# A change to a kernel

A Trainium2 kernel in raw Bass. Each change is traced through the code before it is run; then its result is given, and at the end why.

## The inputs

The reference program's inputs, by name, type and shape:

~~~text
L0_attn_x: float32 [4, 512, 512]
L0_attn_wq: float32 [512, 4096]
L0_attn_wk: float32 [512, 1024]
L0_attn_wv: float32 [512, 1024]
L0_attn_wo: float32 [4096, 512]
L0_ffn_weight: float32 [512, 512]
L0_ffn_scale_param: float32 [512]
L0_c: float32 [4, 512]
L0_wmod: float32 [512, 3072]
L1_attn_Wq: float32 [512, 512]
L1_attn_bq: float32 [512]
L1_attn_Wk: float32 [512, 512]
L1_attn_bk: float32 [512]
L1_attn_Wv: float32 [512, 512]
L1_attn_bv: float32 [512]
L1_attn_Wo: float32 [512, 512]
L1_attn_bo: float32 [512]
L1_ffn_route_w: float32 [8, 512]
L1_ffn_A: float32 [8, 16, 512]
L1_ffn_Bw: float32 [8, 512, 16]
L1_c: float32 [4, 512]
L1_wmod: float32 [512, 3072]
~~~

## The kernel

This version passes the check below. Parts that the changes do not touch are left out, as marked.

~~~python
from contextlib import ExitStack
import numpy as np
import concourse.bass as bass
from concourse import mybir
F32 = mybir.dt.float32
F32R = mybir.dt.float32r
BF16 = mybir.dt.bfloat16
I32 = mybir.dt.int32
ALU = mybir.AluOpType
ACT = mybir.ActivationFunctionType
AX = mybir.AxisListType
P = 128
B, T, D = 4, 512, 512
KT = D // P
HB = 2
NT = HB * T // P
TT = T // P
G, R0, HD = 8, 4, 128
# ... lines 19 to 26 left out
LANES = 32
# ... lines 28 to 49 left out
    def sb(self, name, shape, dt=F32):
        return self.ctx.enter_context(self.nc.sbuf_tensor(f"{self.name}_{name}", shape, dt))
    def ps(self, name, shape):
        return self.ctx.enter_context(self.nc.psum_tensor(f"{self.name}_{name}", shape, F32))
    def sem(self, name):
        s = self.ctx.enter_context(self.nc.semaphore(f"{self.name}_{name}", num=FIRST_SEM + len(self.sems)))
        self.sems.append(s.num)
        return s
# ... lines 58 to 65 left out
        sb = lambda n, s, dt=F32: ctx.enter_context(nc.sbuf_tensor(f"{n}{half}", s, dt))
# ... lines 67 to 82 left out
        sb = lambda n, s, dt=F32: ctx.enter_context(nc.sbuf_tensor(f"{n}{half}", s, dt))
# ... lines 84 to 107 left out
        sb = lambda n, s, dt=F32: ctx.enter_context(nc.sbuf_tensor(f"{n}{half}", s, dt))
# ... lines 109 to 118 left out
        sb = lambda n, s, dt=F32: ctx.enter_context(nc.sbuf_tensor(f"{n}{half}", s, dt))
# ... lines 120 to 132 left out
        sb = lambda n, s, dt=F32: ctx.enter_context(nc.sbuf_tensor(f"{n}{half}", s, dt))
        self.a, self.half = a, half
# ... lines 135 to 138 left out
        for which, gate in ((2, self.ga), (3, self.gb)):
# ... lines 140 to 144 left out
def load_gates(eng, held, a, which, half, sem):
    for b in range(HB):
        eng.dma_start(held.gate[:, b, :], a["gates"][which, half * HB + b:half * HB + b + 1, :].to_broadcast([P, D])).then_inc(sem, 16)
    eng.wait_ge(sem, 16 * HB)
class GroupWeights:
    def __init__(self, ctx, nc, a, half):
        sb = lambda n, s, dt=F32: ctx.enter_context(nc.sbuf_tensor(f"{n}{half}", s, dt))
# ... lines 152 to 156 left out
        self.oh, self.ol = sb("woh", [P, R0, D], F32R), sb("wol", [P, R0, D], F32R)
# ... lines 158 to 174 left out
    def split_lo(self, what, i, engine=None):
# ... lines 176 to 178 left out
def stage_first(nc, held, a, half, weights):
    with Stage(nc, f"ln{half}") as st:
        x, y, hh, hl = held.x, held.y, held.hh, held.hl
# ... lines 182 to 186 left out
        pT = [st.ps(f"pT{i}", [P, T]) for i in range(HB * KT)]
# ... lines 188 to 208 left out
        with nc.Block() as block:
# ... lines 210 to 238 left out
            def _(dve):
# ... lines 240 to 244 left out
                def normalise(b, count):
# ... lines 246 to 263 left out
                    for j in tiles:
                        nc.vector.tensor_scalar(xn[:, j, :], x[:, j, :], mv[:, j, 0:1], rstd[:, j:j + 1],
                                                ALU.subtract, ALU.mult).then_inc(xn_done, 1)
                if half == 0:
# ... lines 268 to 278 left out
                    for ci in range(2):
                        nc.vector.tensor_scalar(held.modT[:, 0, ci], summed[:, ci], float(ci), None, ALU.add).then_inc(mod_done, 1)
# ... lines 281 to 286 left out
                for k in range(KT):
                    dve.wait_ge(act_hi, KT + k + 1)
                    nc.vector.tensor_tensor(hl[:, k, T:2 * T], hf[:, KT + k, :], hh[:, k, T:2 * T].bitcast(F32),
                                            ALU.subtract).then_inc(dve_lo, 1)
            @block.tensor
            def _(pe):
                def turn(b):
                    for j in range(TT):
                        pe.wait_ge(xn_done, b * TT + j + 1)
                        for k in range(KT):
                            mm = pe.transpose(pT[b * KT + k][:, j * P:(j + 1) * P], xn[:, b * TT + j, k * P:(k + 1) * P],
                                              held.ident)
                    mm.then_inc(turned, 1)
                if half == 0:
                    pe.wait_ge(ident_in, 16)
                    pe.wait_ge(silu_done, 1)
                    for i in range(2):
                        pe.wait_ge(wm_in[i], 16)
                        for k in range(KT):
                            mm = pe.matmul(pM[i][k * LANES:(k + 1) * LANES, :], held.silu[:, k, 0, :], wm[i][:, k, :], start=True, stop=True)
                        mm.then_inc(mod_full, 1)
                turn(0)
                if half == 0:
                    for i in range(2):
                        pe.wait_ge(mod_kept, i + 1)
                        for m in range(KT):
                            mm = pe.matmul(summed[:, i, m], kept[i][:, m * P:(m + 1) * P], held.pick, start=True, stop=True)
                        mm.then_inc(mod_summed, 1)
# ... lines 315 to 317 left out
            def _(act):
# ... lines 319 to 325 left out
                def weight_his():
                    act.wait_ge(w_in, 32)
                    for what, i in FIRST_PARTS:
                        weights.split_hi(what, i).then_inc(split_hi, 1)
                if half:
                    weight_his()
                if half == 0:
                    for i in range(2):
                        act.wait_ge(mod_full, i + 1)
                        nc.scalar.copy(kept[i][:], pM[i][:]).then_inc(mod_kept, 1)
                for b in range(HB):
# ... lines 337 to 339 left out
                    for k in range(KT):
                        i = b * KT + k
                        nc.scalar.activation(hf[:, i, :], pT[i][:], ACT.Identity,
                                             bias=held.modh[:, 0, 0, k, b:b + 1],
                                             scale=held.modh[:, 0, 1, k, b:b + 1]).then_inc(scaled, 1)
                    for k in range(KT):
                        act.wait_ge(scaled, b * KT + k + 1)
                        nc.scalar.copy(hh[:, k, b * T:(b + 1) * T], hf[:, b * KT + k, :]).then_inc(act_hi, 1)
                    if half == 0 and b == 0:
                        weight_his()
GB = 8
UNITS = GB * HB
NH = UNITS * R0
KEYS_AT = [None] + [R0 * (u - 1) + (u > 1) for u in range(1, UNITS)]
VALUES_AT = [None] + [R0 * (u - 1) + 2 for u in range(1, UNITS)]
STEP_KINDS = [[(kind, at.index(n)) for kind, at in (("K", KEYS_AT), ("V", VALUES_AT)) if n in at]
              + [("Q", n + 2)] * (n + 2 < NH) for n in range(NH)]
STEP_KINDS[0].reverse()
PROJ = [("K", 0), ("Q", 0), ("V", 0), ("Q", 1)] + [p for step in STEP_KINDS for p in step]
STEP_PROJ = [[PROJ.index(p) for p in step] for step in STEP_KINDS]
ROPE = [e for e, (kind, _) in enumerate(PROJ) if kind != "V"]
S_AT = [(1, 0), (0, 0), (1, P), (2, 0)]
S_OF = [[1], [0, 2], [3]]
# ... lines 363 to 372 stand in the diff
    for i in range(R0):
        at[i // 2].append(("o", i, 0, None))
    for gr in range(GB - 1):
        n0 = 2 * R0 * gr
        used = lambda kind, i: PROJ.index((kind, i))
        at[n0 + 2].append(("kv", 0, gr + 1, used("K", 2 * gr + 1)))
        at[n0 + 3].append(("kv", 1, gr + 1, used("V", 2 * gr + 1)))
        for i in range(R0):
            at[n0 + 3 + i if i < 3 else n0 + 6].append(("q", i, gr + 1, used("Q", n0 + R0 + i)))
        for i in range(R0):
            at[n0 + 8 + i].append(("o", i, gr + 1, 4 * (4 * gr + 2 + i // 2) + 3))
    return at
SPLITS = weight_splits()
SPLIT_LIST = [s for step in SPLITS for s in step]
LATER = [(0, 2), (0, 5), (1, 2), (1, 5), (0, 3), (0, 4), (1, 0), (1, 1), (1, 3), (1, 4)]
NGATE = 4
LATER_AT = 55
STEP_OF = [0] * 4 + [n for n, step in enumerate(STEP_PROJ) for e in step]
# ... lines 391 to 410 stand in the diff
        pj = st.ps("pj", [P, T])
# ... lines 412 to 417 stand in the diff
        v_out, v_turned, v_hi, v_lo = st.sem("v_out"), st.sem("v_turned"), st.sem("v_hi"), st.sem("v_lo")
        sined, roped, rope_hi, rope_lo = st.sem("sined"), st.sem("roped"), st.sem("rope_hi"), st.sem("rope_lo")
        s_full, max_done, exp_done = st.sem("s_full"), st.sem("max_done"), st.sem("exp_done")
        recip, normed = st.sem("recip"), st.sem("normed")
        pt_full, pt_hi, pt_lo = st.sem("pt_full"), st.sem("pt_hi"), st.sem("pt_lo")
# ... lines 423 to 429 stand in the diff
        sign_in, scale_step = st.sem("sign_in"), st.sem("scale_step")
        rows_out, gate_in = st.sem("rows_out"), st.sem("gate_in")
        later = LATER if half == 0 else []
        if later:
# ... lines 434 to 440 left out
        bank = [pj] * len(PROJ)
        bank[1], bank[2], bank[4] = pO, pW, pW
        NTILES = NH // 2 * TT
        first_gated, first_new, first_stat, newton = (st.sem(n) for n in ("first_gated", "first_new", "first_stat", "newton"))
        stats = st.sb("stats", [P, TT, 6])
        var, half_var, step = (st.sb(n, [P, TT]) for n in ("var", "half_var", "step"))
# ... lines 447 to 457 stand in the diff
            @block.sync
            def _(sp):
# ... lines 460 to 467 stand in the diff
                    wts.load_qkv(sp, qkv_in, i + 1)
# ... lines 469 to 474 stand in the diff
                        sp.dma_start(wts.raw_o[:], a["w_sign"].rearrange("(k p) n -> p k n", p=P)).then_inc(sign_in, 16)
                    if j:
                        sp.wait_ge(chunk_full, j)
                    sp.dma_start(wts.raw_q[:], a["wmod0" if l == 0 else "wmod1"][:, c * D:(c + 1) * D].rearrange("(k p) n -> p k n", p=P)
                                 ).then_inc(chunk_in, 16)
                    if j == 7:
                        sp.wait_ge(rows_out, 16)
                        load_gates(sp, held, a, 0, half, gate_in)
                    if j == 6:
                        sp.wait_ge(gate_left, 1)
                        sp.dma_start(a["gates"].rearrange("g b (m p) -> (g b m) p", p=P), grow).then_inc(rows_out, 16)
                if later:
                    sp.wait_ge(scale_step, 3)
# ... lines 488 to 493 stand in the diff
                    kind, i = PROJ[e]
                    if kind == "V":
                        pe.wait_ge(v_out, i + 1)
                    else:
                        pe.wait_ge(cosed, ROPE.index(e) + 1)
                def project(e):
                    kind, i = PROJ[e]
                    before = [f for f in range(e) if bank[f] is bank[e]]
                    if before:
                        free(before[-1])
                    if later and STEP_OF[e] > LATER_AT:
                        pe.wait_ge(chunk_kept, STEP_OF[e] - LATER_AT)
                    u = i // R0 if kind == "Q" else i
                    b, group = u % HB, u // HB
                    if group:
                        pe.wait_ge(w_lo, split_no(*(("q", i % R0) if kind == "Q" else ("kv", int(kind == "V"))), group))
                    t = slice(b * T, (b + 1) * T)
                    n = 0
                    for k in range(KT):
                        if kind == "Q":
                            c = slice((i % R0) * HD, (i % R0 + 1) * HD)
# ... lines 515 to 518 left out
                        for wp, hp in ((wh, hh), (wh, hl), (wl, hh)):
                            mm = pe.matmul(bank[e][:], wp, hp[:, k, t], start=(n == 0), stop=(n == 3 * KT - 1))
                            n += 1
                    mm.then_inc(proj_full, 1)
                def turn_values(u):
                    pe.wait_ge(v_out, u + 1)
                    if u:
                        pe.wait_ge(pt_lo, 3 * (R0 * u - 2) + 2)
                    for j in range(TT):
                        mm = pe.transpose(pT[1][:, j * P:(j + 1) * P], vt[:, j * P:(j + 1) * P], held.ident)
                    mm.then_inc(v_turned, 1)
                def scores(n):
                    u, r = n // R0, n % 2
                    q, k = PROJ.index(("Q", n)), PROJ.index(("K", u))
                    def part(i, parts):
                        s, c = S_AT[i]
                        t, wide = slice(i * P, (i + 1) * P), max((i + 1) * P, NARROW)
                        for m in parts:
                            qp, kp = ((qh, kh), (qh, kl), (ql, kh))[m]
                            mm = pe.matmul(pS[s][:, c:c + wide], qp[r][:, t], kp[u % 2][:, 0:wide], start=(m == 0), stop=(m == 2))
                        return mm
                    def drained(s):
                        if n:
                            pe.wait_ge(max_done, 4 * (n - 1) + S_MAXES[s])
                    pe.wait_ge(rope_hi, ROPE.index(q) + 1)
                    pe.wait_ge(rope_lo, ROPE.index(k) + 1)
                    drained(0)
                    part(1, (0, 1))
                    drained(1)
                    part(0, (0, 1))
                    pe.wait_ge(rope_lo, ROPE.index(q) + 1)
                    part(1, (2,)).then_inc(s_full, 1)
# ... lines 551 to 556 stand in the diff
                        if k == 0 and later and n > LATER_AT + 1:
                            pe.wait_ge(chunk_left, n - LATER_AT - 1)
                        if 3 * n + k >= 2:
                            pe.wait_ge(pt_lo, 3 * n + k - (1 if k == 0 else 2) if k < 2 else 3 * n + 1)
                        if k == 1 and n % R0 == R0 - 1 and n + 1 < NH:
                            pe.wait_ge(v_lo, n // R0 + 2)
                        if k == 1 and n == 0:
                            pe.wait_ge(v_lo, 1)
                        for j in js:
                            for i in range(j, TT):
                                c = PT_OFF[j] - PT_CHUNK[k][0] + (i - j) * P
# ... lines 568 to 592 stand in the diff
                        free(4)
# ... lines 594 to 606 stand in the diff
                    n = LATER_AT + j
                    if j < len(later):
                        free(max(e for e in range(len(PROJ)) if bank[e] is pj and STEP_OF[e] <= n))
                        if j:
                            pe.wait_ge(chunk_kept, j)
                        pe.wait_ge(chunk_in, 16 * (j + 1))
                        for k in range(KT):
                            mm = pe.matmul(pj[k * LANES:(k + 1) * LANES, :], held.silu[:, k, later[j][0], :], wts.raw_q[:, k, :],
                                           start=True, stop=True)
# ... lines 616 to 621 stand in the diff
                            pe.wait_ge(gate_step, 5)
                            pe.transpose(pT[0][0:NGATE * B * KT, T - P:], gT[:].rearrange("p g b m -> p (g b m)"), held.ident).then_inc(gate_turned, 1)
                        for m in range(KT):
                            mm = pe.matmul(pT[0][:, m * B:(m + 1) * B], kept[(j - 1) % 2][:, m * P:(m + 1) * P], held.pick, start=True, stop=True)
                        mm.then_inc(chunk_summed, 1)
# ... lines 627 to 630 left out
                for n in range(NH):
                    if n == 0:
                        for e in STEP_PROJ[0]:
                            project(e)
                    pe.wait_ge(normed, n + 1)
                    turn(n, ((0, (0,)), (1, (1,))))
                    for e in step_e(n, 1):
# ... lines 638 to 655 stand in the diff
                    out_proj(d)
            @block.scalar
            def _(act):
                def leave(e):
                    kind, i = PROJ[e]
                    act.wait_ge(proj_full, e + 1)
                    if kind == "V":
                        if i:
                            act.wait_ge(v_turned, i)
                        nc.scalar.copy(vt[:], bank[e][:]).then_inc(v_out, 1)
                        return
                    r = ROPE.index(e)
                    if r >= 2:
                        act.wait_ge(rope_lo, r - 1)
                    scale = QS if kind == "Q" else 1.0
                    nc.scalar.mul(rot[r % 2][0:64, :], bank[e][64:128, :], scale).then_inc(rotated, 1)
                    nc.scalar.mul(rot[r % 2][64:128, :], bank[e][0:64, :], scale).then_inc(rotated, 1)
                def value_his(u):
                    act.wait_ge(v_turned, u + 1)
                    if u >= 2:
                        act.wait_ge(o_full, R0 * (u - 1))
                    nc.scalar.copy(vh[u % 2][:], pT[1][:]).then_inc(v_hi, 1)
                def exps(n):
                    r = n % 2
                    for s, tiles in enumerate(S_OF):
                        act.wait_ge(max_done, 4 * n + S_MAXES[s])
# ... lines 682 to 685 left out
                            ins = nc.scalar.activation(p, p, ACT.Exp, scale=-1.0,
                                                       bias=nmax[r][:, i:i + 1], accum_out=den[r][:, i:i + 1])
                        ins.then_inc(exp_done, 1)
# ... lines 689 to 698 stand in the diff
                        act.wait_ge(chunk_summed, j - 1)
                    nc.scalar.copy(kept[j % 2], pj[:]).then_inc(chunk_kept, 1)
                def weight_his(n):
                    for what, i, group, user in SPLITS[n]:
                        if what != "o":
                            act.wait_ge(qkv_in, 32 * group)
                            act.wait_ge(proj_full, user + 1)
                        else:
                            act.wait_ge(wo_in, 16 * (group + 1))
                            if user is not None:
                                act.wait_ge(w_full, user + 1)
                        wts.split_hi(what, i).then_inc(w_hi, 1)
                for e in range(4):
                    leave(e)
                value_his(0)
                exps(0)
                for n in range(NH):
                    if n == 0:
                        for e in STEP_PROJ[0]:
                            leave(e)
                    pt_his(n, (0, 1))
                    for e in step_e(n, 1):
# ... lines 721 to 738 stand in the diff
            def _(dve):
                def leave(e):
                    kind, i = PROJ[e]
                    if kind == "V":
                        return
                    r = ROPE.index(e)
                    dve.wait_ge(rotated, 2 * r + 2)
                    scale = QS if kind == "Q" else 1.0
                    nc.vector.scalar_tensor_tensor(full[r % 2][:], bank[e][:], scale, held.cosT, ALU.mult,
                                                   ALU.mult).then_inc(cosed, 1)
                def value_los(u):
                    dve.wait_ge(v_hi, u + 1)
                    nc.vector.tensor_tensor(vl[u % 2][:], pT[1][:], vh[u % 2][:].bitcast(F32), ALU.subtract).then_inc(v_lo, 1)
                def rope_parts(e):
                    kind, i = PROJ[e]
                    if kind == "V":
                        return
                    r = ROPE.index(e)
# ... lines 757 to 759 left out
                    if kind == "K" and i >= 2:
                        dve.wait_ge(s_full, 3 * R0 * (i - 1))
                    dst = kh[i % 2] if kind == "K" else qh[i % 2]
                    nc.vector.tensor_copy(dst[:], full[r % 2][:]).then_inc(rope_hi, 1)
                def maxes(n):
# ... lines 765 to 768 left out
                    for s, tiles in enumerate(S_OF):
                        dve.wait_ge(s_full, 3 * n + s + 1)
                        for i in tiles:
                            w, c = (i + 1) * P, S_AT[i][1]
                            nc.vector.tensor_tensor_reduce(prob[r][:, P_OFF[i]:P_OFF[i] + w], pS[s][:, c:c + w],
                                                           held.mask[:, T - w:T], -1.0, LARGEST, ALU.add, ALU.min,
                                                           nmax[r][:, i:i + 1]).then_inc(max_done, 1)
                def pt_los(n, ks):
# ... lines 777 to 784 stand in the diff
                    dve.wait_ge(recip, n + 1)
                    for i in range(TT):
                        p = prob[n % 2][:, P_OFF[i]:P_OFF[i] + (i + 1) * P]
                        ins = nc.vector.tensor_scalar(p, p, rden[n % 2][:, i:i + 1], None, ALU.mult)
                    ins.then_inc(normed, 1)
                def add(d):
                    dve.wait_ge(w_full, d + 1)
                    if d >= TT:
                        dve.wait_ge(w_added, d - TT + 1)
                    j = (d // (2 * TT)) % HB * TT + d % TT
                    nc.vector.tensor_tensor(y[:, j, :], wbank(d)[:], y[:, j, :], ALU.add).then_inc(w_added, 1)
# ... lines 796 to 800 left out
                def first_residual(j):
                    dve.wait_ge(first_gated, j + 1)
                    nc.vector.tensor_tensor(held.x[:, j, :], held.x[:, j, :], y[:, j, :], ALU.add).then_inc(first_new, 1)
# ... lines 804 to 820 left out
                def modulation(j):
# ... lines 822 to 824 left out
                    if j == NGATE:
                        dve.wait_ge(gate_turned, 1)
                        nc.vector.tensor_copy(grow, pT[0][0:NGATE * B * KT, T - P:]).then_inc(gate_left, 1)
                    if j < NGATE:
                        nc.vector.tensor_copy(gT[:, j].rearrange("p b m -> p m b"), got).then_inc(chunk_left, 1)
                    else:
                        ci = (0, 1, 3, 4).index(c)
                        nc.vector.tensor_scalar(held.modT[:, l, ci], got, float(ci % 2), None, ALU.add).then_inc(chunk_left, 1)
# ... lines 833 to 842 left out
                def sign_scale():
                    dve.wait_ge(sign_in, 32)
                    nc.vector.tensor_reduce(row_scale[:], wts.raw_o[:], AX.X, ALU.add, apply_absolute_value=True).then_inc(scale_step, 1)
                    dve.wait_ge(scale_step, 1)
# ... lines 847 to 854 stand in the diff
                rope_parts(1)
                leave(3)
                value_los(0)
# ... lines 858 to 860 left out
                for n in range(NH):
                    if n == 0:
                        for e in STEP_PROJ[0]:
                            leave(e)
                    pt_los(n, (0, 1))
                    for e in step_e(n, 1):
                        leave(e)
                    if n + 1 < NH:
                        maxes(n + 1)
                    for e in step_e(n, 1):
                        rope_parts(e)
                    if n == 0:
                        rope_parts(STEP_PROJ[0][0])
                    if n + 1 < NH:
# ... lines 875 to 899 stand in the diff
                first_norm()
                for d in range(NTILES - TT, NTILES):
                    if later and d % 2:
                        modulation(len(later) - 1 - (NTILES - 1 - d) // 2)
                    add(d)
            @block.gpsimd
            def _(pool):
                def rope(e):
                    kind, i = PROJ[e]
                    if kind == "V":
                        return
                    r = ROPE.index(e)
                    pool.wait_ge(rotated, 2 * r + 2)
                    nc.gpsimd.tensor_tensor(rot[r % 2][:], rot[r % 2][:], held.sinT, ALU.mult).then_inc(sined, 1)
                    pool.wait_ge(sined, r + 1)
                    pool.wait_ge(cosed, r + 1)
                    nc.gpsimd.tensor_tensor(full[r % 2][:], full[r % 2][:], rot[r % 2][:], ALU.add).then_inc(roped, 1)
                def rope_lo_part(e):
                    kind, i = PROJ[e]
# ... lines 919 to 923 left out
                    nc.gpsimd.tensor_tensor(lo[:], full[r % 2][:], hi[:].bitcast(F32), ALU.subtract).then_inc(rope_lo, 1)
# ... lines 925 to 939 left out
                pool.wait_ge(gate_in, 16 * HB)
                pool.wait_ge(w_added, FIRST_ADDED)
                for j in range(TT):
                    nc.gpsimd.tensor_tensor(y[:, j, :], y[:, j, :], held.gate[:, 0, :], ALU.mult).then_inc(first_gated, 1)
LO = 32
def stage_middle(nc, held, a, hf, signs, qkv, gates, later, kd0, half):
    with Stage(nc, f"mid{half}") as st:
        x, y, hh, hl, gate = held.x, held.y, held.hh, held.hl, held.gate
# ... lines 948 to 954 left out
        pT = [st.ps(f"pT{k}", [P, T]) for k in range(KT)]
# ... lines 956 to 961 left out
        full, z_done, marked, replaced, put, z_gated = (st.sem(n) for n in (
            "full", "z_done", "marked", "replaced", "put", "z_gated"))
        gate_in = st.sem("gate_in")
# ... lines 965 to 972 left out
        NB = len(rest)
# ... lines 974 to 989 left out
        with nc.Block() as block:
            @block.sync
            def _(sp):
# ... lines 993 to 1001 left out
                for n, (w, b, m) in enumerate(items):
                    src = rest[n % NB]
# ... lines 1004 to 1139 left out
            def _(pe):
                def turn(i):
                    b = batch(i)
                    into = pT
                    if i == LAST:
                        into = pF
                        pe.wait_ge(z_done, NT)
                    elif i:
                        pe.wait_ge(scaled, i * KT)
                    for j in range(TT):
                        if i == LAST:
                            pe.wait_ge(last_xn, j + 1)
                        else:
                            pe.wait_ge(xn_done, i * TT + j + 1)
                        for k in range(KT):
                            mm = pe.transpose(into[k][:, j * P:(j + 1) * P], y[:, b * TT + j, k * P:(k + 1) * P], held.ident)
                    mm.then_inc(turned, 1)
                def signed(j):
# ... lines 1158 to 1161 left out
                    for k in range(KT):
                        mm = pe.matmul(pF[j % 4][:], hf[j // TT][:, k, j % TT * P:(j % TT + 1) * P], sgn[:, k, :],
                                       start=(k == 0), stop=(k == KT - 1))
                    mm.then_inc(full, 1)
                def project(n):
# ... lines 1167 to 1174 left out
                    for k in range(KT):
# ... lines 1176 to 1179 left out
                        for i, (wp, hp) in enumerate(((wh, hh), (wh, hl), (wl, hh))):
                            mm = pe.matmul(item_bank(n)[:], wp[:, w, k, c], hp[:, k, b * T:(b + 1) * T],
# ... lines 1182 to 1195 left out
            def _(act):
# ... lines 1197 to 1215 left out
                def leave(n):
                    w, b, m = items[n]
                    act.wait_ge(p_full, n + 1)
                    if w == 2:
                        if n >= NB:
                            act.wait_ge(stored[n % NB], stored_by[n - NB])
                        nc.scalar.activation(rest[n % NB].rearrange("p (r l j) -> p j r l", r=4, j=4),
                                             item_bank(n)[:].rearrange("p (j r l) -> p j r l", j=4, r=4), ACT.Identity,
                                             bias=bias[:, w, m:m + 1]).then_inc(left, 1)
                        return
                    if w == 0:
                        act.wait_ge(b_scaled, 1)
                    if kq[n] >= KT:
                        act.wait_ge(flipped, kq[n] - KT + 1)
                    nc.scalar.activation(flat[kq[n] % KT], item_bank(n)[:], ACT.Identity, bias=bias[:, w, m:m + 1],
                                         scale=D1 ** -0.5 if w == 0 else 1.0).then_inc(left, 1)
# ... lines 1232 to 1242 left out
VW = D1 + 1
UB = 4
LU = LO // UB
LC = 4
TC = 4 * LC
# ... lines 1248 to 1253 left out
def stage_heads_and_finish(nc, held, a, kd0, out, ws, gates, half):
    with Stage(nc, f"tail{half}") as st:
        NR, NS, NO, NK, NV = 4, 2, 3, 4, 3
# ... lines 1257 to 1266 left out
        at = st.sb("at", [P, KT, HB * T])
# ... lines 1268 to 1276 left out
        pS = [st.ps(f"pS{i}", [P, TC, H1]) for i in range(NS)]
        pOf = [st.ps(f"pO{i}", [P, D]) for i in range(NO)]
        pO = [p[:, 0:LC * 4 * VW].rearrange("p (l r x) -> p l r x", l=LC, r=4) for p in pOf]
# ... lines 1280 to 1344 left out
        def gather(eng, b, j):
            for q in range(4):
                src = o[b][32 * j:32 * j + 32].rearrange("p (k q) r l -> p q k (r l)", q=4)[:, q]
                eng.dma_start(at[32 * q:32 * q + 32, :, b * T + j * P:b * T + (j + 1) * P], src).then_inc(at_in[b][j], 16)
        with nc.Block() as block:
# ... lines 1350 to 1379 left out
            def _(pe):
                def scores(c):
# ... lines 1382 to 1386 left out
                    for l in range(LC):
                        for r in range(4):
                            mm = pe.matmul(pS[c % NS][32 * r:32 * r + 32, 4 * l:4 * l + 4, :],
# ... lines 1390 to 1392 left out
                def weigh(c):
                    u, s0 = c // CU, c % CU * TC
                    if c % CU == 0:
                        pe.wait_ge(v_in[u], 64)
                    pe.wait_ge(turned, c + 1)
                    if c >= NO:
                        pe.wait_ge(o_left, c - NO + 1)
                    for l in range(LC):
                        for j in range(4):
                            mm = pe.matmul(pO[c % NO][32 * j:32 * j + 32, l], pt[c % NR][:, 4 * l + j, :],
                                           bd[u % NV][:, :, :, s0 + 4 * l + j], start=True, stop=True)
                    mm.then_inc(pv_full, 1)
                def project(j):
                    pe.wait_ge(at_in[j // TT][j % TT], 64)
                    wait_bank(pe, "o", j)
                    for k in range(KT):
                        mm = pe.matmul(bank("o", j)[:], at[:, k, j * P:(j + 1) * P], out.w[:, k, :],
                                       start=(k == 0), stop=(k == KT - 1))
                    mm.then_inc(p_full, 1)
                def turn(j):
                    pe.wait_ge(xn_done, j + 1)
                    wait_bank(pe, "t", j)
                    for k in range(KT):
                        mm = pe.transpose(bank("t", j)[:, k * P:(k + 1) * P], xn[:, j % TT, k * P:(k + 1) * P], held.ident)
                    mm.then_inc(x_turned, 1)
                def down(j):
                    pe.wait_ge(scaled, KT * (j + 1))
                    wait_bank(pe, "a", j)
                    for k in range(KT):
                        mm = pe.matmul(bank("a", j)[:, 0:NA], hf[:, j % TT, k], ws.wA[:, k, :],
                                       start=(k == 0), stop=(k == KT - 1))
                    mm.then_inc(a_full, 1)
                def turn_weights(g):
                    pe.wait_ge(routed, g + 1)
                    wait_bank(pe, "w", g)
                    for j in groups[g]:
                        mm = pe.transpose(bank("w", g)[:, j % TT * P:(j % TT + 1) * P], wt[:, j % TT, :], held.ident)
# ... lines 1430 to 1658 left out
def build(nc, a):
    with ExitStack() as ctx:
        sb = lambda n, s, dt=F32: ctx.enter_context(nc.sbuf_tensor(n, s, dt))
        held = Held()
        W = 3 * T + P + NE + B
        held.consts = sb("consts", [P, W])
        held.cosT, held.sinT = held.consts[:, 0:T], held.consts[:, T:2 * T]
        held.ident = held.consts[:, 2 * T:2 * T + P]
        held.mask = held.consts[:, 2 * T + P:3 * T + P]
        held.ranks = held.consts[:, 3 * T + P:3 * T + P + NE]
        held.pick = held.consts[:, 3 * T + P + NE:]
        held.modT = sb("modT", [P, 2, 4, KT, B])
        held.silu = sb("silu", [P, KT, 2, LANES])
        held.mean_var, held.rstd, held.shift = sb("mean_var", [P, TT, 2]), sb("rstd", [P, TT]), sb("shift", [P, TT])
        held.x, held.y = sb("x", [P, NT, D]), sb("y", [P, NT, D])
        held.gate = sb("gate", [P, HB, D])
        def features(fctx, name):
            fsb = lambda n, s, dt=F32: fctx.enter_context(nc.sbuf_tensor(f"{name}_{n}", s, dt))
            held.hh, held.hl = fsb("hh", [P, KT, HB * T], F32R), fsb("hl", [P, KT, HB * T], F32R)
        for half in range(B // HB):
# ... lines 1679 to 1686 left out
            with ExitStack() as octx:
# ... lines 1688 to 1690 left out
                with ExitStack() as qctx:
                    features(qctx, f"second{half}")
                    qkv = QkvWeights(qctx, nc, a, half)
                    with ExitStack() as sctx:
                        hf = [sctx.enter_context(nc.sbuf_tensor(f"mid{half}_hf{b}", [P, KT, T], F32)) for b in range(HB)]
# ... lines 1696 to 1730 left out
~~~

## The check

Each version is built for the chip and then run in the instruction-level simulator with its race detector on. The run must end, and the outputs must be finite and agree with the reference within bounds. A version can fail by a data race, a semaphore race, a deadlock, NaN or inf, wrong values, a read of memory that it has not written, or a refusal by the build. The simulator fills memory that was never written with NaN and refuses most reads of bytes that still belong to an earlier tile. The race detector takes semaphore waits and drains, with what follows from them, as order. Queue order serves between TensorE's matmuls and transposes, except in the row-tile case below; on another engine it does not order a compute instruction's write after an earlier compute instruction's read, whatever the distance. It also counts as data races, when nothing orders them, two engines on one PSUM bank and 32-partition quadrant, reads included; two matmuls from different row tiles of one tiling mode into one bank and quadrant; and two Pool instructions in which different Q7 cores both read or both write the same 16 partitions, the cores being counted from each operand's start partition. A wait on an engine's compute instruction covers its earlier compute instructions. Most reads of SBUF or PSUM bytes last written under another tensor's name are refused, padding included.

## Change 1, to the kernel above

~~~diff
--- before.py
+++ after.py
@@ -363,10 +363,9 @@
 S_MAXES = [1, 3, 4]
 P_OFF = [P * i * (i + 1) // 2 for i in range(TT)]
 NARROW = 192
-PAD = NARROW - P
-PT_OFF = [0, 4 * P, 8 * P + PAD, 7 * P + PAD]
-PT_CHUNK = ((0, 4 * P), (4 * P, 3 * P), (7 * P + PAD, 3 * P))
-PT_OF = (0, 1, 2, 2)
+PT_OFF = [0, 4 * P, 7 * P, 9 * P]
+PT_CHUNK = ((0, 4 * P), (4 * P, 3 * P), (7 * P, 3 * P))
+HALF_T = T // 2
 LARGEST = 3e38
 def weight_splits():
     at = [[] for _ in range(NH)]
@@ -391,20 +390,20 @@
 def stage_groups(nc, held, a, wts, half):
     QS = HD ** -0.5
     with Stage(nc, f"gqa{half}") as st:
-        hh, hl, y = held.hh, held.hl, held.y
+        hh, hl, x, y = held.hh, held.hl, held.x, held.y
         kh = [st.sb(f"kh{b}", [P, T], F32R) for b in range(2)]
         kl = [st.sb(f"kl{b}", [P, T], F32R) for b in range(2)]
-        vt = st.sb("vt", [P, T])
+        vt = held.gate[:, 0, :]
         vh = [st.sb(f"vh{b}", [P, T], F32R) for b in range(2)]
         vl = [st.sb(f"vl{b}", [P, T], F32R) for b in range(2)]
         qh = [st.sb(f"qh{i}", [P, T], F32R) for i in range(2)]
         ql = [st.sb(f"ql{i}", [P, T], F32R) for i in range(2)]
-        rot = [st.sb(f"rot{i}", [P, T]) for i in range(2)]
-        full = [st.sb(f"full{i}", [P, T]) for i in range(2)]
+        rot = [x[:, TT + i, :] for i in range(2)]
+        full = [x[:, TT + 2 + i, :] for i in range(2)]
         prob = [st.sb(f"prob{i}", [P, 10 * P]) for i in range(2)]
-        pth, ptl = st.sb("pth", [P, 10 * P + PAD], F32R), st.sb("ptl", [P, 10 * P + PAD], F32R)
-        oh = [st.sb(f"oh{i}", [P, T], F32R) for i in range(4)]
-        ol = [st.sb(f"ol{i}", [P, T], F32R) for i in range(4)]
+        pth, ptl = st.sb("pth", [P, 2, 10 * P], F32R), st.sb("ptl", [P, 2, 10 * P], F32R)
+        oh = [st.sb(f"oh{i}", [P, 2, T], F32R) for i in range(2)]
+        ol = [st.sb(f"ol{i}", [P, 2, T], F32R) for i in range(2)]
         nmax = [st.sb(f"nmax{i}", [P, TT]) for i in range(2)]
         den = [st.sb(f"den{i}", [P, TT]) for i in range(2)]
         rden = [st.sb(f"rden{i}", [P, TT]) for i in range(2)]
@@ -412,6 +411,7 @@
         pS = [st.ps(f"pS{i}", [P, T]) for i in range(3)]
         pT = [st.ps(f"pT{i}", [P, T]) for i in range(2)]
         pO, pW = st.ps("pO", [P, T]), st.ps("pW", [P, D])
+        early, late = (p[:].rearrange("p (h t) -> p h t", h=2) for p in (pO, pS[2]))
         qkv_in, wo_in = st.sem("qkv_in"), st.sem("wo_in")
         proj_full = st.sem("proj_full")
         rotated, cosed = st.sem("rotated"), st.sem("cosed")
@@ -423,7 +423,7 @@
         o_full, o_hi, o_lo = st.sem("o_full"), st.sem("o_hi"), st.sem("o_lo")
         w_full, w_added = st.sem("w_full"), st.sem("w_added")
         w_hi, w_lo = st.sem("w_hi"), st.sem("w_lo")
-        padded = st.sem("padded")
+        x_back = st.sem("x_back")
         chunk_in, chunk_full, chunk_kept, chunk_summed, chunk_left = (st.sem(n) for n in (
             "chunk_in", "chunk_full", "chunk_kept", "chunk_summed", "chunk_left"))
         gate_step, gate_turned, gate_left = st.sem("gate_step"), st.sem("gate_turned"), st.sem("gate_left")
@@ -447,11 +447,13 @@
         NEWTON = 3
         FIRST_ADDED = NTILES - 2 * TT
         def wbank(d):
-            return pO if d >= NTILES - TT and d % 2 else pW
+            return pO if d % TT == 1 or d == NTILES - 1 else pW
         def split_no(what, i, group):
             return next(n for n, s in enumerate(SPLIT_LIST) if s[:3] == (what, i, group)) + 1
         def last_split(kinds, group):
             return max(n for n, s in enumerate(SPLIT_LIST) if s[0] in kinds and s[2] == group) + 1
+        def key_step(n):
+            return any(PROJ[e][0] == "K" for e in step_e(n, 1))
         def step_e(n, slot):
             return [e for e in STEP_PROJ[n] if n and (PROJ[e][0] == "Q") == (slot == 0)]
         with nc.Block() as block:
@@ -460,8 +462,6 @@
                 wts.load_o(sp, wo_in, 0)
                 if later:
                     sp.dma_start(sp_scale[:], a["scale_param"]).then_inc(sign_in, 16)
-                else:
-                    load_gates(sp, held, a, 0, half, gate_in)
                 for i in range(GB - 1):
                     if i:
                         sp.wait_ge(w_lo, last_split(("q", "kv"), i))
@@ -469,6 +469,9 @@
                     sp.wait_ge(w_lo, last_split(("o",), i))
                     wts.load_o(sp, wo_in, i + 1)
                 sp.wait_ge(w_lo, last_split(("q", "kv"), GB - 1))
+                sp.wait_ge(v_turned, UNITS)
+                if not later:
+                    load_gates(sp, held, a, 0, half, gate_in)
                 for j, (l, c) in enumerate(later):
                     if j == 6:
                         sp.wait_ge(w_lo, last_split(("o",), GB - 1))
@@ -488,6 +491,7 @@
                     sp.dma_start(a["row_scale"].rearrange("(k p) -> p k", p=P), row_scale[:], allow_slow_non_contiguous=True).then_inc(rows_out, 16)
                     sp.wait_ge(rows_out, 32)
                 sp.wait_ge(wo_in, 16 * GB)
+                sp.wait_ge(x_back, 16)
             @block.tensor
             def _(pe):
                 def free(e):
@@ -551,6 +555,8 @@
                     part(0, (2,))
                     part(2, (0, 1, 2)).then_inc(s_full, 1)
                     drained(2)
+                    if n >= 3:
+                        pe.wait_ge(o_lo, (n - 1) // 2 * 2)
                     part(3, (0, 1, 2)).then_inc(s_full, 1)
                 def turn(n, jobs):
                     for k, js in jobs:
@@ -568,25 +574,26 @@
                                 mm = pe.transpose(pT[k % 2][:, c:c + P],
                                                   prob[n % 2][:, P_OFF[i] + j * P:P_OFF[i] + (j + 1) * P], held.ident)
                         mm.then_inc(pt_full, 1)
-                def weigh(n):
-                    u = n // R0
-                    if n == 0:
-                        pe.wait_ge(padded, 2)
+                def weigh(p, out, blocks):
+                    u, m, last = 2 * p // R0, 0, 3 * len(blocks) - 1
+                    for j, chunk, at, src, w in blocks:
+                        pe.wait_ge(pt_lo, 3 * (2 * p + 1) + chunk + 1)
+                        v = slice(j * P, (j + 1) * P)
+                        for vp, pp in ((vh, pth), (vh, ptl), (vl, pth)):
+                            mm = pe.matmul(out[:, :, at:at + w], vp[u % 2][:, v], pp[:, :, src:src + w], start=(m == 0), stop=(m == last))
+                            m += 1
+                    mm.then_inc(o_full, 1)
+                def weigh_early(p):
+                    if p == 0:
                         pe.wait_ge(cosed, 2)
                     else:
-                        pe.wait_ge(o_lo, n)
-                    pe.wait_ge(v_lo, u + 1)
-                    m = 0
-                    for j in range(TT):
-                        pe.wait_ge(pt_lo, 3 * n + PT_OF[j] + 1)
-                        w = max((TT - j) * P, NARROW)
-                        v = slice(j * P, (j + 1) * P)
-                        end = PT_OFF[j] + (TT - j) * P
-                        pc = slice(end - w, end)
-                        for vp, pp in ((vh, pth), (vh, ptl), (vl, pth)):
-                            mm = pe.matmul(pO[:, T - w:], vp[u % 2][:, v], pp[:, pc], start=(m == 0), stop=(m == 11))
-                            m += 1
-                    mm.then_inc(o_full, 1)
+                        pe.wait_ge(w_added, TT * (p - 1) + 2)
+                    pe.wait_ge(v_lo, 2 * p // R0 + 1)
+                    weigh(p, early, [(0, 0, 0, PT_OFF[0], 2 * P), (1, 1, P, PT_OFF[1], P)])
+                def weigh_late(p):
+                    pe.wait_ge(max_done, 4 * min(2 * p + 3, NH))
+                    weigh(p, late, [(0, 0, 0, PT_OFF[0] + 2 * P, 2 * P), (1, 1, 0, PT_OFF[1] + P, 2 * P),
+                                    (2, 2, 0, PT_OFF[2], 2 * P), (3, 2, P, PT_OFF[3], P)])
                 def out_proj(d):
                     pair, i = d // TT, d % TT
                     if d == 0:
@@ -594,13 +601,14 @@
                     if i == 0:
                         pe.wait_ge(o_lo, 2 * pair + 2)
                         pe.wait_ge(w_lo, split_no("o", (2 * pair + 1) % R0, pair // (R0 * HB // 2)))
-                    if d:
-                        pe.wait_ge(w_added, d if wbank(d) is wbank(d - 1) else d - 1)
+                    before = [f for f in range(max(0, d - TT), d) if wbank(f) is wbank(d)]
+                    if before:
+                        pe.wait_ge(w_added, before[-1] + 1)
                     t = slice(i * P, (i + 1) * P)
                     m = 0
                     for h in (2 * pair, 2 * pair + 1):
                         for op, wp in ((oh, wts.oh), (oh, wts.ol), (ol, wts.oh)):
-                            mm = pe.matmul(wbank(d)[:], op[h % 4][:, t], wp[:, h % R0, :], start=(m == 0), stop=(m == 5))
+                            mm = pe.matmul(wbank(d)[:], op[pair % 2][:, h % 2, t], wp[:, h % R0, :], start=(m == 0), stop=(m == 5))
                             m += 1
                     mm.then_inc(w_full, 1)
                 def modulate(j):
@@ -616,6 +624,7 @@
                         mm.then_inc(chunk_full, 1)
                     if j:
                         pe.wait_ge(chunk_kept, j)
+                        pe.wait_ge(pt_lo, 3 * min(n, NH - 1) + 3)
                         if j > 1:
                             pe.wait_ge(chunk_left, j - 1)
                         if j == NGATE + 1:
@@ -638,18 +647,30 @@
                         project(e)
                     if n + 1 < NH:
                         scores(n + 1)
-                    turn(n, ((2, (2, 3)),))
+                    if key_step(n):
+                        turn(n, ((2, (2, 3)),))
                     for e in step_e(n, 0):
                         project(e)
-                    if n >= 2:
-                        out_proj(2 * (n - 2))
+                    if not key_step(n):
+                        turn(n, ((2, (2, 3)),))
                     if n % R0 == 2 and n // R0 + 1 < UNITS:
                         turn_values(n // R0 + 1)
-                    weigh(n)
-                    if later and n >= LATER_AT:
-                        modulate(n - LATER_AT)
-                    if n >= 2:
-                        out_proj(2 * (n - 2) + 1)
+                    p = n // 2
+                    if n % 2 == 0:
+                        if p:
+                            out_proj(TT * (p - 1))
+                            out_proj(TT * (p - 1) + 1)
+                        if later and n >= LATER_AT:
+                            modulate(n - LATER_AT)
+                        if p:
+                            out_proj(TT * (p - 1) + 2)
+                    else:
+                        weigh_early(p)
+                        if p:
+                            out_proj(TT * (p - 1) + 3)
+                        weigh_late(p)
+                        if later and n >= LATER_AT:
+                            modulate(n - LATER_AT)
                 for d in range(NTILES - TT, NTILES):
                     if later and d % 2:
                         modulate(len(later) - (NTILES - 1 - d) // 2)
@@ -689,10 +710,15 @@
                 def pt_his(n, ks):
                     for k in ks:
                         act.wait_ge(pt_full, 3 * n + k + 1)
-                        if n:
-                            act.wait_ge(o_full, n)
+                        if n >= 2:
+                            act.wait_ge(o_full, n // 2 * 2)
                         c, w = PT_CHUNK[k]
-                        nc.scalar.copy(pth[:, c:c + w], pT[k % 2][:, 0:w]).then_inc(pt_hi, 1)
+                        nc.scalar.copy(pth[:, n % 2, c:c + w], pT[k % 2][:, 0:w]).then_inc(pt_hi, 1)
+                def output_hi(p, part):
+                    act.wait_ge(o_full, 2 * p + part + 1)
+                    if p >= 2:
+                        act.wait_ge(w_full, TT * (p - 1))
+                    nc.scalar.copy(oh[p % 2][:, :, part * HALF_T:(part + 1) * HALF_T], (early, late)[part]).then_inc(o_hi, 1)
                 def keep(j):
                     act.wait_ge(chunk_full, j + 1)
                     if j >= 2:
@@ -721,18 +747,28 @@
                         leave(e)
                     if n + 1 < NH:
                         exps(n + 1)
-                    pt_his(n, (2,))
+                    if n == NH - 2:
+                        act.wait_ge(rope_lo, len(ROPE))
+                        act.dma_start(x[:, TT:2 * TT, :], a["x"][(half * HB + 1) * T:(half * HB + 2) * T, :].rearrange("(j p) d -> p j d", p=P)
+                                      ).then_inc(x_back, 16)
+                    if key_step(n):
+                        pt_his(n, (2,))
                     for e in step_e(n, 0):
                         leave(e)
+                    if not key_step(n):
+                        pt_his(n, (2,))
                     if n % R0 == 2 and n // R0 + 1 < UNITS:
                         value_his(n // R0 + 1)
-                    act.wait_ge(o_full, n + 1)
-                    if n >= 4:
-                        act.wait_ge(w_full, 4 * ((n - 4) // 2) + 4)
-                    nc.scalar.copy(oh[n % 4][:], pO[:]).then_inc(o_hi, 1)
-                    if 0 <= n - LATER_AT < len(later):
-                        keep(n - LATER_AT)
-                    weight_his(n)
+                    if n % 2 == 0:
+                        if 0 <= n - LATER_AT < len(later):
+                            keep(n - LATER_AT)
+                        weight_his(n)
+                    else:
+                        output_hi(n // 2, 0)
+                        weight_his(n)
+                        output_hi(n // 2, 1)
+                        if 0 <= n - LATER_AT < len(later):
+                            keep(n - LATER_AT)
                 for j in range(NH - LATER_AT, len(later)):
                     keep(j)
             @block.vector
@@ -777,8 +813,13 @@
                     for k in ks:
                         dve.wait_ge(pt_hi, 3 * n + k + 1)
                         c, w = PT_CHUNK[k]
-                        nc.vector.tensor_tensor(ptl[:, c:c + w], pT[k % 2][:, 0:w], pth[:, c:c + w].bitcast(F32),
+                        nc.vector.tensor_tensor(ptl[:, n % 2, c:c + w], pT[k % 2][:, 0:w], pth[:, n % 2, c:c + w].bitcast(F32),
                                                 ALU.subtract).then_inc(pt_lo, 1)
+                def output_lo(p, part):
+                    dve.wait_ge(o_hi, 2 * p + part + 1)
+                    t = slice(part * HALF_T, (part + 1) * HALF_T)
+                    nc.vector.tensor_tensor(ol[p % 2][:, :, t], (early, late)[part], oh[p % 2][:, :, t].bitcast(F32),
+                                            ALU.subtract).then_inc(o_lo, 1)
                 def norms(n):
                     dve.wait_ge(exp_done, 3 * n + 3)
                     nc.vector.reciprocal(rden[n % 2][:], den[n % 2][:]).then_inc(recip, 1)
@@ -847,8 +888,6 @@
                     nc.vector.tensor_scalar(row_scale[:], row_scale[:], 1.0 / D, 1e-8, ALU.mult, ALU.max).then_inc(scale_step, 1)
                     dve.wait_ge(scale_step, 2)
                     nc.vector.tensor_tensor(row_scale[:], row_scale[:], sp_scale[:], ALU.mult).then_inc(scale_step, 1)
-                nc.vector.memset(pth[:, 7 * P:7 * P + PAD].bitcast(F32), 0.0).then_inc(padded, 1)
-                nc.vector.memset(ptl[:, 7 * P:7 * P + PAD].bitcast(F32), 0.0).then_inc(padded, 1)
                 leave(0)
                 leave(1)
                 rope_parts(0)
@@ -875,25 +914,33 @@
                         norms(n + 1)
                     if n == NH - 1:
                         first_residual(2)
-                    pt_los(n, (2,))
+                    if key_step(n):
+                        pt_los(n, (2,))
+                    for e in step_e(n, 0):
+                        leave(e)
+                    if not key_step(n):
+                        pt_los(n, (2,))
                     if n == NH - 1:
                         first_residual(3)
-                    for e in step_e(n, 0):
-                        leave(e)
-                    if n >= 2:
-                        add(2 * (n - 2))
                     if n % R0 == 2 and n // R0 + 1 < UNITS:
                         value_los(n // R0 + 1)
+                    p = n // 2
+                    if n % 2:
+                        output_lo(p, 0)
+                    if p:
+                        add(TT * (p - 1) + 3 * (n % 2))
                     for e in step_e(n, 0) if n else STEP_PROJ[0][1:]:
                         rope_parts(e)
-                    dve.wait_ge(o_hi, n + 1)
-                    nc.vector.tensor_tensor(ol[n % 4][:], pO[:], oh[n % 4][:].bitcast(F32), ALU.subtract).then_inc(o_lo, 1)
+                    if n % 2:
+                        output_lo(p, 1)
+                    elif p:
+                        add(TT * (p - 1) + 1)
                     if later and n > LATER_AT:
                         modulation(n - LATER_AT - 1)
                         if n == NH - 2:
                             sign_scale()
-                    if n >= 2:
-                        add(2 * (n - 2) + 1)
+                    if n % 2 == 0 and p:
+                        add(TT * (p - 1) + 2)
                     if n == NH - 2:
                         first_residual(0)
                         first_residual(1)
~~~

### Trace

1. The hunks in order.
 - Constants: PAD and PT_OF go; PT_OFF = [0,512,896,1152], chunks (0,512),(512,384),(896,384); HALF_T = 256.
 - Buffers: `vt` becomes `held.gate[:, 0, :]`; `rot`, `full` become x tiles 4..7; pth/ptl become [P,2,1280]; oh/ol become 2 x [P,2,512]. `early` views pO, `late` views pS[2].
 - Semaphores: `padded` goes, `x_back` arrives. `wbank`: pO for d%4==1 or the last d.
 - sync: the gate load moves behind `v_turned >= UNITS`; a final wait on x_back.
 - tensor: `scores` gains an o_lo wait; `weigh` works on pairs, in two halves; `out_proj` waits on its bank's previous user; `modulate` gains a pt_lo wait; the step order changes.
 - scalar: pt_his, output_hi, the x reload, step order. vector: output_lo, step order, memsets removed.

2. Space. Gone per partition: vt 2 KiB, rot 4, full 4, the pad. pth/ptl grow from 1344 to 2560 words each, +9728 bytes together; oh/ol stay at 8 KiB each. Net is about -512 bytes, so no sum is needed.

3. Chunk layout. j=0: 4P at 0; j=1: 3P at 4P; j=2: 2P at 7P; j=3: P at 9P. `turn` uses c = PT_OFF[j]-PT_CHUNK[k][0]+(i-j)*P: for k=2, j=2 gives 0,P and j=3 gives 2P. Width 384 is filled. Good.

4. Weigh blocks. early covers queries 0..255: j=0 src 0 w 256; j=1 (i=1) src 512 w 128 at 128. late covers 256..511: j=0 src 256; j=1 src 640 (i=2,3); j=2 src 896; j=3 src 1152 at 128. The indices are right. `out[:, :, at:at+w]` is [P,2,w], 512 columns at most, in one bank. The first matmul covers all 512 columns with start, so the bits are cleared and every column is overwritten before partial-width ones accumulate. Moving F32R [P,2,256] is one operand with two free dims; at 128 wide it streams 256 columns, above NARROW. Heads 2p and 2p+1 share u (R0=4), so vh[u%2] serves both.

5. pth reuse. pt_his(n) waits o_full >= n//2*2: n=2 needs 2, both halves of pair 0. n=3 needs 2. n=62 needs 62, all pairs to 30. ptl is written after pt_hi, which is behind the same wait. weigh waits pt_lo >= 3(2p+1)+chunk+1; head 2p's count is below that. pT free for `turn` is by pt_lo, unchanged. Is step 2's PE turn able to proceed before weigh_late(0) at step 1? PE issues weigh_late(0) in step 1, before turn(2). No cycle.

6. Other order: V hi. value_his(u), u>=2, waits o_full >= 4(u-1): u=2 needs 4. Formerly one o_full per head; now two per pair, so 4 means heads 0..3, the same. It runs at n%4==2, u = n//4+1: at n=6, u=2, o_full 4 came at step 3. For DVE, vl follows v_hi. turn_values(u) waits pt_lo >= 3(4u-2)+2, at n=4u-2: chunk 1 of that head, in pT[1]. PE has already issued turn k=2 into pT[0]; pT[1] is free. At step n+1 turn(1) into pT[1] waits v_lo >= n//4+2 at n%4==3, good.

7. pS[2] as `late`. part(3) of scores uses S_AT[3]=(2,0). weigh_late(p) waits max_done >= 4*min(2p+3,64): all maxes of heads up to 2p+2, whose scores were issued in step 2p+1 (scores(n+1)). p=0: 12 maxes. DVE issues maxes(2) in step 1 before output_lo. p=31: 256 = 4*64. Good. Next use: scores(n) waits o_lo >= (n-1)//2*2 for n>=3: scores(3), issued in step 2, waits 2: output_lo(0,1), issued by DVE in step 1. scores(4) in step 3 waits 2, and weigh_late(1) comes later in step 3. scores(5) in step 4 waits 4. Good. Reads by ACT output_hi precede DVE's output_lo via o_hi, so o_lo covers both.

8. pO as `early`. weigh_early(p) waits w_added >= 4(p-1)+2, covering tile 4(p-1)+1, the pO user. For p=1 this is d=1, whose out_proj is at step 2; DVE add(1) is in step 2 after rope_parts. At p=1 the previous early read (output_lo(0,0)) must also be finished: out_proj(1) in pO must wait for it. out_proj(0) with i==0 waits o_lo >= 2*pair+2 = 2: both halves of pair 0. Good. p=0: pO was bank of PROJ[1]; cosed >= 2 says the DVE read finished; ACT reads rotated, on which cosed waits (rotated 2r+2). Good.

9. d=0: none. d=1: pO, before none; o_lo covers. d=2: pW, before [0], waits w_added 1. d=3: waits 3. d=4: before [0,2,3], waits 4. d=5: before [1], waits 2, and again early(1) is covered by d=4's o_lo 4. Last: d=127 is pO, before 125; 126 is pW. For d=124..127 in the tail, early(31) was covered at d=124 by o_lo 64.

10. DVE adds at step n: even n: after value_los, add(4(p-1)); then add(+1), add(+2). Odd: add(+3). PE: even issues +0,+1,+2; odd +3. At odd steps PE issues weigh_early before out_proj +3; DVE does output_lo(p,0), then add +3; ACT output_hi(p,0). PE then weigh_late waits maxes (already issued) and pt_lo chunk 2. No cycle: output_lo(p,0) needs weigh_early, which needs add +1 from the even step. The DVE rope_parts at odd steps stand between add and output_lo(p,1); their `leave` needs rotated from ACT's leave, issued before output_hi. Good.

11. Even-step cycle test: PE out_proj(4(p-1)+2) waits w_added for tile +0, a DVE add that waits w_full only. modulate(n) at even steps stands before out_proj +2; DVE's add(+1) precedes modulation(n-LATER_AT-1), which needs chunk_summed, and add +2 follows. modulate(j) sums chunk j-1 after chunk_kept j: keep(j-1), ACT step n-1. It needs the matmul chunk_full j, which waits chunk_in, from sync. The order holds.

12. modulate's new wait: `pe.wait_ge(pt_lo, 3 * min(n, NH - 1) + 3)`: pT[0] is being used after chunk 2 of head n. DVE pt_los(n,(2,)) is before these. Then turn(n+1) k=0 waits chunk_left >= n+1-LATER_AT-1 for n+1 > 56: at step 57, chunk_left 1, from modulation(0) issued by DVE in step 56. modulate(1) occurs at step 56. Consistent. And chunk 0's pj: project(e) with STEP_OF > 55 waits chunk_kept STEP_OF-55: step 56 needs keep(0), in ACT's step 55 last. `scores(57)` comes before that project on PE, fine. At odd 55: modulate(0) is after weigh_late, ACT keep(0) after output_hi. Fine.

13. key_step order. If K is projected in a step, turn chunk 2 stands before the slot-0 project; otherwise after. The three engines agree: PE, ACT, DVE all branch on key_step(n). At n=0, step_e(0,1) is empty, so key_step(0) is false: turn after slot 0, which is empty. The Q projection in slot 0 uses pj; leave(e) by ACT then DVE. Does ACT leave of Q wait on rope_lo r-1, from Pool, which follows DVE's rope_parts? In a step with K and Q, rope_parts for K come before. Without K, the prior Q's rope_parts were in the preceding step. Good. For r at V-steps likewise.

14. oh/ol reuse. output_hi(p,·), p>=2, waits w_full >= 4(p-1): p=2 needs 4, tiles 0..3, all of pair 0, out_proj(3) issued at step 3. output_hi(2,0) is at step 5. ol is behind o_hi. weight_his "o" entries wait w_full user+1 with user 4*(4gr+2+i//2)+3: for gr=0,i=0 user=11, pair 2's last... wo group gr serves pairs R0*HB/2=4 per group, pairs 0..3; head i uses wts.oh[:, i], i=0,1 in even pairs, last even pair 2, tiles 8..11. Its position is at step n0+8+i = 8 (i=0): ACT step 8 waits w_full 12. out_proj(11) is issued by PE at step 7 (p=3: 4*2+3=11). Good. i=2,3: pair 3, tile 15, at steps 10, 11; out_proj(15) at step 9. Good. The Q split at n0+3+i uses proj_full, at odd steps now between the output_hi calls; projections of that step were issued earlier by PE. For n0+2 "kv" user K(2gr+1) likewise.
 out_proj(16), step 10 (p=5), i==0, waits the lo of split ("o",1,1). That was placed at step 9; out_proj(16) runs in step 10. Pair 5 (h%R0=3) waits i=3 at step 11, issued at step 12. Good.

15. x tiles 4..7 as rot/full. Are they live? half 0 and 1: x is the residual; reload from a["x"] puts rows of batch 1 back, as original x. stage_first reads held.x in normalise; first_residual touches tiles j=0..3 only, so tiles 4..7 are original until reload. Reload on ACT waits rope_lo >= len(ROPE), at n = NH-2 = 62. The last Q is n+2=63 at step 61; its rope_parts are DVE step 61, Pool follows. Rope_lo all done covers rot and full readers: Pool's read of rot precedes rope_lo on Pool in order; DVE's rope_hi read of full: does rope_lo wait rope_hi? It reads `hi`, lines left out, but it subtracts hi so it must. ACT rot writes precede rotated. Good. The layout "(j p) d -> p j d" matches if the load did, unprinted but normal; the shape is [128,4,512]. x_back is waited on by sync, closing the stage by Block end.

16. vt in gate[:,0,:]. Is held.gate live in half 0/1 before? load_gates for later runs at j==7, after v_turned UNITS (sync waits first). For half 1 the gate from the preceding half is dead by then. Pool's gate use is behind gate_in. v_turned 16 is reached at step 58 (n=58, u=15). The sync wait is then before the chunk loads: the loop's `for j` starts after v_turned >= 16, i.e. step 58. But modulate(0) at PE step 55 waits `chunk_in, 16*(0+1)`, fed by the sync's j=0 load of wmod into raw_q, which now stands behind `sp.wait_ge(v_turned, UNITS)`. Does V(15) turn come before step 55?

17. Run that count: turn_values(u) is at n%4==2, u=n//4+1. UNITS = GB*HB = 16, so u=15 gives n//4=14, n=58. Hold on the arithmetic: n//R0+1 < UNITS allows n//4 up to 14, n=56..59, n%4==2 is 58. v_turned reaches 16 only at PE step 58. PE at step 55 in half 0 executes modulate(0): `pe.wait_ge(chunk_in, 16 * (j + 1))` with j=0. PE blocks there, in order, before step 58; sync blocks on v_turned >= 16, which PE alone increments, once per turn_values. 18. Cross-check against the schedule table: VALUES_AT[15] = 4*14+2 = 58, so V(15) is projected only in step 58, and project(e) there waits chunk_kept 3. The new sync wait is unconditional (only `load_gates` is under `if not later`). So in half 0: sync needs v_turned 16; PE needs chunk_in 16 at step 55 with v_turned at 15 (u=0..14, the last at n=54). The only printed chunk_in increment is the sync loop's. No line closes this circle.

19. Weighing. The banks, chunk offsets, pair counts, weight reuse and x reload all close on printed waits. The wait on v_turned placed ahead of the chunk loop forms a cycle in half 0, on every schedule, before any output is complete. The forecast is a hang at head step 55.

Verdict before the run: it deadlocks (chance of passing: 4 in 100).

### Result

The version failed with a data race.

~~~text
PsumBankConflict: PSUM bank conflict (core 0): PE WRITE(gqa0_pT0) and the earlier Activation READ(gqa0_pT0) both use PSUM bank 4, partitions 0-31, and nothing orders them: the earlier instruction is Activation instruction #51 and engine PE is only synchronized with Activation instructions through #50.
Prior Instruction I-5969 : ACT TensorCopy wait:S[gqa0_pt_full]>=3 out=[dt.float32r@gqa0_pth_set+896:[[2560, 128], [1, 384]]] in=[dt.float32@gqa0_pT0_set:[[512, 128], [1, 384]]]  update:S[gqa0_pt_hi]++1
Current Instruction I-532 :  PE Matmult wait:S[gqa0_pt_lo]>=2 out=[dt.float32@gqa0_pT0_set:[[512, 128], [1, 128]]] in=[dt.float32@consts_set+1024:[[1676, 128], [1, 128]], dt.float32@gqa0_prob1_set:[[1280, 128], [1, 128]]] start_tensor_calc=True stop_tensor_calc=True is_transpose=True tile_size=(128, 128) tile_position=(0, 0) 
~~~

## Trying a fix

Engine PE writes `gqa0_pT0` in `turn(1, ...)`, chunk 0, after `pt_lo` >= 2. The earlier Activation read is chunk 2 of head 0, `pt_full` >= 3. For k == 0 the wait counts 3 * n - 1, but that bank's last read ends at 3 * n, here 3. The old `weigh(n)` supplied the missing count every step, through `PT_OF[j]` = 2. The change weighs only at odd steps, so even heads lose it; step 5 misses this. `turn` itself can wait for 3 * n: delaying `weigh` cannot help, since none stands between heads 0 and 1. Counts for k = 1 and 2 already fit. `modulate` received its own wait. Separately, steps 16 to 18 find a real cycle on `v_turned`; only half 1's early gate load needs that wait, as half 0's is behind `gate_left`.

~~~diff
--- before.py
+++ after.py
@@ -470,6 +470,6 @@
                     wts.load_o(sp, wo_in, i + 1)
                 sp.wait_ge(w_lo, last_split(("q", "kv"), GB - 1))
-                sp.wait_ge(v_turned, UNITS)
                 if not later:
+                    sp.wait_ge(v_turned, UNITS)
                     load_gates(sp, held, a, 0, half, gate_in)
                 for j, (l, c) in enumerate(later):
@@ -564,5 +564,5 @@
                             pe.wait_ge(chunk_left, n - LATER_AT - 1)
                         if 3 * n + k >= 2:
-                            pe.wait_ge(pt_lo, 3 * n + k - (1 if k == 0 else 2) if k < 2 else 3 * n + 1)
+                            pe.wait_ge(pt_lo, 3 * n - k if k < 2 else 3 * n + 1)
                         if k == 1 and n % R0 == R0 - 1 and n + 1 < NH:
                             pe.wait_ge(v_lo, n // R0 + 2)
~~~

The new counts are 3 * n, 3 * n - 1 and 3 * n + 1. Count 3 * n is reached by `pt_los(n - 1, (2,))` in the preceding step, so no cycle arises. In half 0 the chunk loads start before step 55 again, and `gate_turned`, then `gate_left`, order the gate load after the last value transpose on PE. No space is added. The main risk is an ordering that rests on left-out Pool or vector lines. Chance of passing: 77 in 100.

The patched version passed the check.

The run confirms that the patched version builds, ends and has no race; it was not run on a chip. It cures the fault and gives up no part of the change. "so even heads lose it" is too broad: from step 2, `out_proj(TT * (p - 1) + 2)` waits for an `add` behind that `pt_los`, so only step 0 lacked order. The `v_turned` move was not tested alone.

## Why change 1 failed

The deciding rule is the check's, and the Trainium skill's PSUM page has it too: two engines on one bank and quadrant need an order. Here that takes a wait on PE, before the write, whose count covers the read. Before the change `weigh(n)` did, on every trip. The page says that the hardware does not arbitrate, so an overlap on a chip raises an error or gives wrong data; `pT[0]` could also be overwritten before it is read.

The trace in hindsight. Step 5 failed: "pT free for `turn` is by pt_lo, unchanged." The wait was unchanged, but its count was never worked out. Step 1 listed the replacement of `weigh` without the wait that went with it. Step 12 saw `modulate` gain a wait of `3n+3` for the same bank, because of chunk 2, and did not ask whether `turn` chunk 0 needed the same. Step 11's "a DVE add that waits w_full only" is false from d = 4 on, where `add` also waits on `w_added`, a count of DVE's own earlier adds, which does no harm. Its "The order holds" overlooked that the chunk loads on sync stood behind `v_turned`, as steps 16 to 18 then found. Step 15's "tiles 4..7 are original until reload" is false as worded: `rot` and `full` are written there, which is why the reload is needed.

Step 19's claim that the banks all close on printed waits was false for `pT[0]`. It forecast the hang; the race at head 1 comes long before step 55.

The cycle of steps 16 to 18 stands in the printed lines, but no run reached it. The patched version does not have it: its `v_turned` wait on sync stands only under `if not later`. In `half` 0 the gate load at j == 7 follows `rows_out`, hence `gate_left` and `gate_turned`, which PE signals after its last value transpose.

To carry over. When a change drops a wait, or makes it rarer, and that wait also ordered the reuse of a buffer such as a PSUM bank, find for each writer of the buffer a remaining wait whose count covers the last reader, the first trip included, even if the writer's own lines are unchanged.
